# A change to a kernel

A Trainium2 kernel in raw Bass. Each change is traced through the code before it is run; then its result is given, and at the end why.

## The inputs

From the reference program:

~~~python
kernel_name = 'mk_adaln_attn_ffn_d1_seqx_r4_b85a25'
~~~

The reference program's inputs, by name, type and shape:

~~~text
x: float32 [64, 64, 512]
itok_B_1_198: int32 [64]
itok_B_0_6: int32 [64]
L0_cond_weights: float32 [200, 64, 64]
L0_attn_Wq: float32 [512, 512]
L0_attn_bq: float32 [512]
L0_attn_Wk: float32 [512, 256]
L0_attn_bk: float32 [256]
L0_attn_Wv: float32 [512, 256]
L0_attn_bv: float32 [256]
L0_attn_Wo: float32 [512, 512]
L0_attn_bo: float32 [512]
L0_attn_Wr: float32 [512, 16]
L0_attn_br: float32 [16]
L0_cond2_W: float32 [512, 512]
L0_cond2_A: float32 [8, 16, 512]
L0_cond2_Bm: float32 [8, 512, 16]
L0_cond2_scalings: float32 [8]
L0_ffn_gate_W_packed: int32 [4096, 256]
L0_ffn_gate_scales: float32 [4096, 16]
L0_ffn_up_W_packed: int32 [4096, 256]
L0_ffn_up_scales: float32 [4096, 16]
L0_ffn_down_W_packed: int32 [512, 2048]
L0_ffn_down_scales: float32 [512, 128]
~~~

## The kernel

This version passes the check below. Parts that the changes do not touch are left out, as marked.

~~~python
from contextlib import ExitStack
import numpy as np
import concourse.bass as bass
from concourse import mybir
F32 = mybir.dt.float32
F32R = mybir.dt.float32r
I32 = mybir.dt.int32
U32 = mybir.dt.uint32
BF16 = mybir.dt.bfloat16
ALU = mybir.AluOpType
ACT = mybir.ActivationFunctionType
AX_X = mybir.AxisListType.X
# ... lines 13 to 16 left out
TOK = 256
# ... lines 18 to 24 left out
HI, LO = 0, 1
THREE = [(HI, HI), (HI, LO), (LO, HI)]
def build(nc, a, out):
    B, C, D = a["x"].shape
    NCP = a["gate_packed"].shape[0]
    KC = D // P
    NB = TOK // C
    NP = NB // 2
    NT = B // NB
# ... lines 34 to 39 left out
    HALF = TILE // 2
    TOPK = C // 2
    MIXES = 4
    assert D == TILE and C == 64 and KC == 4 and NS == 4 and NQ == 4 and NF == 8 and NG == 8 and NCP == 16 and NT == 2 * NF
# ... lines 44 to 49 left out
    x_v = a["x"].rearrange("(t q b) c d -> t (b c) q d", q=NP, b=2)
    x1_v = out.rearrange("(t q b) c d -> t (b c) q d", q=NP, b=2)
    out_tiles = out.rearrange("(t e q b) c d -> t (b c) (e q) d", e=2, q=2, b=2)
    cond_rows = a["cond_weights"].rearrange("s c d -> (s c) d")
    with ExitStack() as ctx:
        def sem(name):
            return ctx.enter_context(nc.semaphore(name))
# ... lines 57 to 68 left out
        with ExitStack() as token_stage:
            sb = sb_in(token_stage)
            ps = ps_in(token_stage)
            wq = sb("wq", [P, 2, KC, 512], F32R)
            wk = sb("wk", [P, 2, KC, 256], F32R)
            wv = sb("wv", [P, 2, KC, 256], F32R)
            k_diagonal = sb("k_diagonal", [P, 2, NB, 2, 4, C], F32R)
            x_in = sb("x_in", [P, 2, NP, D], F32)
            wo = sb("wo", [P, 2, KC, 512], F32R)
            with ExitStack() as staging:
                w_stage = sb_in(staging)("w_stage", [P, 2, KC, 512], F32)
                wa_stage = sb_in(staging)("wa_stage", [P, KC, P], F32)
                wb_stage = sb_in(staging)("wb_stage", [P, D], F32)
                batch_rows_f = sb_in(staging)("batch_rows_f", [2 * NB, NB, P], F32)
            probs = sb("probs", [P, NP, KV_HEADS, 2, C], F32)
            probsT = sb("probsT", [P, KV_HEADS, P], F32)
            attnT = sb("attnT", [P, 2, KC, P], F32R)
            x1T = sb("x1T", [P, 2, KC, TOK], F32R)
            hs = sb("hs", [P, 2, KC, TOK], F32R)
            q_parts = sb("q_parts", [P, 2, 2, NB, 2, C], F32R)
            w2 = sb("w2", [P, 2, KC, 512], F32R)
            wr = sb("wr", [P, 2, KC, HEADS], F32R)
            wa = sb("wa", [P, 2, KC, P], F32R)
# ... lines 92 to 107 left out
            mix = sb("mix", [P, MIXES, NP, C], F32)
            mix_tile = sb("mix_tile", [P, 2, NP, 2, C], F32)
            x1 = sb("x1", [P, NP, D], F32)
# ... lines 111 to 115 left out
            rope_in = sb("rope_in", [P, 2, 2, TOK], F32)
            rope_sin = sb("rope_sin", [P, 2, TOK], F32)
            v_sb = sb("v_sb", [P, NP, KV_HEADS, HD], F32)
            row_max = sb("row_max", [P, NP, 2, KV_HEADS], F32)
            row_sum = sb("row_sum", [P, NP, 2, KV_HEADS], F32)
            row_inv = sb("row_inv", [P, NP, 2, KV_HEADS], F32)
            xa = sb("xa", [P, TOK], F32)
            z_sb = xa[0:HEADS, :]
            k_whole = sb("k_whole", [P, 2, TOK], F32R)
            xa_parts = sb("xa_parts", [P, 2, TOK], F32R)
            h_mats = sb("h_mats", [P, 2, NM + 1, P], F32)
            h_out = sb("h_out", [P, NM, 2, P], F32R)
            proj = [ps(f"proj{i}", [P, 512], F32) for i in range(2)]
            scores = [ps(f"scores{q}", [P, 2, KV_HEADS, C], F32) for q in range(NP)]
# ... lines 130 to 135 stand in the diff
            gu_slot = [sb(f"gu_slot{j}", [P, NM, 2, 256], F32R) for j in range(2)]
            first_tile = sb("h_in0", [P, NM, 2, 2, HALF], F32R)
            gu_slot += [sb(f"gu_slot{j}", [P, NM, 2, 256], F32R) for j in range(2, NS)]
            copy_p1 = sb("copy_p1", [P, HALF], F32)
            copy_p6 = sb("copy_p6", [P, HALF], F32)
            copy_p5 = sb("copy_p5", [P, HALF], F32)
            gate_val = sb("gate_val", [P, 2, 2, HALF], F32)
            up_val = sb("up_val", [P, 2, HALF], F32)
# ... lines 144 to 156 left out
        cond_row_ready = sem("cond_row_ready")
        mix_ld = [sem(f"mix_ld{n}") for n in range(MIXES)]
        raw_ld = [sem(f"raw_ld{n}") for n in range(4)]
        raw_hi, raw_lo = sem("raw_hi"), sem("raw_lo")
        mix_cleared, mix_ready = sem("mix_cleared"), sem("mix_ready")
        scores_full, pv_step = sem("scores_full"), sem("pv_step")
        x_ld = [sem("x_ld0"), sem("x_ld1")]
# ... lines 164 to 169 stand in the diff
        k_cleared, k_hi, k_lo, k_ready = sem("k_cleared"), sem("k_hi"), sem("k_lo"), sem("k_ready")
        q_hi, q_ready = sem("q_hi"), [sem("q_ready0"), sem("q_ready1")]
        scores_max, scores_used = sem("scores_max"), sem("scores_used")
        exp_done, sum_step, probs_ready = sem("exp_done"), sem("sum_step"), sem("probs_ready")
        pT_full, pT_used = sem("pT_full"), sem("pT_used")
        pv_full, pv_hi, pv_used = sem("pv_full"), sem("pv_hi"), sem("pv_used")
        turn_full, turn_hi, turn_used = sem("turn_full"), sem("turn_hi"), sem("turn_used")
# ... lines 177 to 191 left out
        acc_stored = [sem("acc_stored0"), sem("acc_stored1")]
        p1_full, p2_full, p6_full, p7_full = sem("p1_full"), sem("p2_full"), sem("p6_full"), sem("p7_full")
        p5_full, p3_full, p4_full = sem("p5_full"), sem("p3_full"), sem("p4_full")
        p1_copied, p6_copied, p5_copied = sem("p1_copied"), sem("p6_copied"), sem("p5_copied")
        gate_first, gate_second, up_first, up_second = sem("gate_first"), sem("gate_second"), sem("up_first"), sem("up_second")
        down_done, down_full, acc_added = sem("down_done"), sem("down_full"), sem("acc_added")
        sq_done, gin_done, tanh_done, gval_done = sem("sq_done"), sem("gin_done"), sem("tanh_done"), sem("gval_done")
# ... lines 199 to 206 stand in the diff
        PRIMED = 1
        AHEAD, BEHIND = "ahead", "behind"
        def uses_before(it, name):
            bank = BANK[name]
            def count(names):
                return sum(BANK[x] == bank for x in names)
            if isinstance(it, str) and it == AHEAD:
                return count(HEAD[:HEAD.index(name)])
            before = USES[:USES.index(name)]
            if isinstance(it, int) and it == 0:
                return count(HEAD) + count([x for x in before if x not in TAIL])
            start = count(HEAD) - count(TAIL)
            if isinstance(it, str) and it == BEHIND:
                return start + (NT - 1) * count(USES) + count(TAIL) + count(BODY) + count(TAIL[:TAIL.index(name)])
            if isinstance(it, int) and it == NT - 1:
                return start + it * count(USES) + count([x for x in before if x not in HEAD])
            return start + it * count(USES) + count(before)
        def full_wait(eng, it, name):
            eng.wait_ge(proj_full[BANK[name]], uses_before(it, name) + 1)
            return proj[BANK[name]]
        def evacuated(eng, it, name):
            eng.wait_ge(proj_free[BANK[name]], uses_before(it, name) + 1 + PRIMED)
# ... lines 229 to 235 left out
        def raw_views(j):
            _, parts, cols, n = RAW[j]
            if cols is None:
                return stages[n][:], parts[:, HI, :], parts[:, LO, :]
            return stages[n][:, :, 0:cols], parts[:, HI], parts[:, LO]
        EARLY = 3
        SLOTS = [2 if t < 2 else 1 for t in range(NT)]
        UNITS = [[divmod(u, 6) for u in range(sum(SLOTS[:t]), sum(SLOTS[:t + 1]))] for t in range(NT)]
# ... lines 244 to 248 left out
        DQ = 8
# ... lines 250 to 259 left out
        def _(sp):
            sp.sem_inc(x1_stored, PRIMED)
# ... lines 262 to 284 left out
            def route(it, t):
                evacuated(sp, it, "z")
# ... lines 287 to 302 left out
            def iteration(t):
# ... lines 304 to 315 left out
                evacuated(sp, t, "o0")
                passed()
                evacuated(sp, t, "o1")
# ... lines 319 to 334 left out
            route(AHEAD, 0)
# ... lines 336 to 340 left out
            evacuated(sp, NT - 2, "q3")
            weights_stored(1)
            load_gate_up(0, 0)
            sp.wait_ge(scores_full, NT * NP)
# ... lines 345 to 353 left out
            evacuated(sp, BEHIND, "h3")
# ... lines 355 to 360 left out
            sp.wait_ge(x1_stored, NT * 16 + PRIMED)
# ... lines 362 to 431 left out
        def _(pool):
# ... lines 433 to 448 left out
            def gather(t):
                if t >= MIXES:
                    pool.wait_ge(mix_ready, (t - MIXES + 1) * 2)
                for q in range(NP):
                    pair = t * NP + q
# ... lines 454 to 459 left out
            def split_store(c, n, step, src, parts, dst, order="p n u h -> p n u h"):
# ... lines 461 to 466 left out
                pool.tensor_copy(parts[:, :, HI, :], src).then_inc(w_step, 1)
                pool.wait_ge(w_step, step + 1)
                pool.tensor_tensor(parts[:, :, LO, :], src, parts[:, :, HI, :].bitcast(F32), ALU.subtract).then_inc(w_step, 1)
# ... lines 470 to 475 left out
            def scale_unit(c, k, last=False):
                row = ROW[k]
                s0 = c * WSTEPS + WSTEP[k]
                pool.wait_ge(dq_step, c * 6 * DQ + (k + 1) * DQ)
                pool.tensor_tensor(lut_v[:, row], lut_v[:, row], signed_scale[:].bitcast(F32), ALU.mult).then_inc(w_step, 1)
                if k < 3:
                    load_packed(c, k + 3)
                elif not last:
                    load_packed(c + 1, k - 3)
            def store_unit(c, k):
# ... lines 486 to 500 left out
                combine(s0 + 2, s2, s1, a11, ALU.subtract)
                split_store(c, n0 + 1, s0 + 3, lut_v[:, THIRD_ROW], w_parts[:, 1], w_scr[c, chunk, :, W_S1:W_S2 + 1])
                combine(s0 + 5, a21, a11, a21, ALU.subtract)
                split_store(c, n0 + 2, s0 + 6, lut_v[:, UP_ROW], w_parts[:, 0], w_scr[c, chunk, :, W_S3:W_A22 + 1])
                combine(s0 + 8, a12, a12, s2, ALU.subtract)
                split_store(c, n0 + 3, s0 + 9, lut_v[:, GATE_ROW, 1:2], w_parts[:, 1, 0:1], w_scr[c, chunk, :, W_S4:W_S4 + 1])
            def k_low(t):
                pool.wait_ge(k_hi, t + 1)
                pool.tensor_tensor(rope_in[:, 0], rope_in[:, 0], k_whole[:].bitcast(F32), ALU.subtract).then_inc(k_lo, 1)
            def q_low(t):
                pool.wait_ge(q_hi, t * 2 + 1)
                pool.tensor_tensor(q_parts[:, LO, 0].rearrange("p b r c -> p r b c"), rope_in[:, 1].rearrange("p r (b c) -> p r b c", c=C),
                                   q_parts[:, HI, 0].rearrange("p b r c -> p r b c").bitcast(F32), ALU.subtract).then_inc(q_ready[0], 1)
            def spread(it, t, c):
                s0 = (t * 2 + c) * 4
                m = h_mats[:, c]
                evacuated(pool, it, f"h{2 * c}")
                passed()
                evacuated(pool, it, f"h{2 * c + 1}")
                passed()
                pool.tensor_tensor(m[:, H_T1], m[:, H_B12], m[:, H_B11], ALU.subtract).then_inc(h_combined, 1)
                pool.tensor_tensor(m[:, H_T3], m[:, H_B22], m[:, H_B12], ALU.subtract).then_inc(h_combined, 1)
                pool.wait_ge(h_combined, s0 + 1)
                pool.tensor_tensor(m[:, H_T2], m[:, H_B22], m[:, H_T1], ALU.subtract).then_inc(h_combined, 1)
                pool.wait_ge(h_combined, s0 + 3)
                pool.tensor_tensor(m[:, H_T4], m[:, H_B21], m[:, H_T2], ALU.subtract).then_inc(h_combined, 1)
            def iteration(t):
                pool.wait_ge(x1_stored, t * 16 + PRIMED)
                passed()
                pool.wait_ge(turn_used, t * NP + PRIMED)
                passed()
                for q in range(NP):
                    ins = pool.tensor_tensor(x1[:, q, :], x_in[:, t % 2, q, :], bo[:], ALU.add)
                ins.then_inc(residual_ready, 1)
                if t > 0:
# ... lines 536 to 544 stand in the diff
                    store_unit(*UNITS[t][0])
                    scale_unit(*UNITS[t][1])
                if t > 0:
                    spread(t, t - 1, 1)
                if t < NT - 1:
                    q_low(t + 1)
            pool.wait_ge(const_ld, N_CONST * 16)
            pool.wait_ge(x_ld[0], 16)
# ... lines 553 to 555 left out
            q_low(0)
# ... lines 557 to 562 left out
            store_unit(*UNITS[NT - 1][-1])
            with pool.Fori(EARLY, NCP - 1) as c:
                for k in range(6):
                    scale_unit(c, k)
                    store_unit(c, k)
            for k in range(6):
                scale_unit(NCP - 1, k, last=True)
# ... lines 570 to 573 left out
        def _(pe):
            def passed():
                pe.sem_inc(pe_passed, 1)
            def ready(it, name):
                pe.wait_ge(proj_free[BANK[name]], uses_before(it, name) + PRIMED)
                return proj[BANK[name]], proj_full[BANK[name]]
            def products(out_ap, pairs, start=True, stop=True):
                for n, (lhsT, rhs) in enumerate(pairs):
                    ins = pe.matmul(out_ap, lhsT, rhs, start=(start and n == 0), stop=(stop and n == len(pairs) - 1))
                return ins
            def mixing(it, t, tt, par, chunks):
# ... lines 585 to 599 stand in the diff
                n = int(name[1])
                products(bank[:, 0:TOK], [(w[:, i, c, n * P:(n + 1) * P], hs[:, j, c, :]) for c in range(KC) for i, j in THREE]).then_inc(done, 1)
            def value(it, q):
                bank, done = ready(it, f"v{q}")
                products(bank[:, 0:256], [(hs[:, i, c, q * P:(q + 1) * P], wv[:, j, c, :]) for c in range(KC) for i, j in THREE]).then_inc(done, 1)
            def score(t, q):
                if not (isinstance(t, int) and t == 0):
                    pe.wait_ge(pT_used, (t - 1) * NP + q + 1)
# ... lines 608 to 610 left out
                for b in range(2):
                    for gc in range(2):
                        for i, j in THREE:
                            ins = pe.matmul(scores[q][:, b, 4 * gc:4 * gc + 4, :].rearrange("p g c -> p (g c)"),
# ... lines 615 to 617 left out
                ins.then_inc(scores_full, 1)
            def turn_probs(t, q):
                pe.wait_ge(probs_ready, t * NP + q + 1)
                for g in range(KV_HEADS):
                    ins = pe.transpose(pT[q][:, g, :], probs[:, q, g].rearrange("p b c -> p (b c)"), identity[:])
                ins.then_inc(pT_full, 1)
            def attend(it, t, q):
                pe.wait_ge(pT_used, t * NP + q + 1)
                pe.wait_ge(pv_used, t * NP + q + PRIMED)
                evacuated(pe, it, f"v{q}")
                passed()
                for b in range(2):
                    if b == 1:
                        pe.wait_ge(pv_step, t * NP + q + 1)
                        passed()
                    rows = slice(b * C, (b + 1) * C)
                    for g in range(KV_HEADS):
                        gc, i = g // 4, g % 4
                        ins = pe.matmul(pv[32 * i:32 * i + 32, gc, :, b, :], v_sb[rows, q, g, :], probsT[rows, g, :],
                                        start=True, stop=True, tile_position=(b * C, 32 * i))
                    ins.then_inc(pv_step if b == 0 else pv_full, 1)
            def turn_rows(it, t, q):
                evacuated(pe, it, f"o{q}")
                pe.wait_ge(turn_used, t * NP + q + PRIMED)
                for c in range(KC):
                    ins = pe.transpose(turn[:, c, :], x1[:, q, c * P:(c + 1) * P], identity[:])
                ins.then_inc(turn_full, 1)
            def out_proj(it, t, q):
                bank, done = ready(it, f"o{q}")
                pe.wait_ge(pv_used, t * NP + q + 1 + PRIMED)
                products(bank[:], [(attnT[:, i, c, :], wo[:, j, c, :]) for c in range(KC) for i, j in THREE]).then_inc(done, 1)
            def adapter_ranks(it, t):
                bank, done = ready(it, "xa")
                pe.wait_ge(turn_used, (t + 1) * NP + PRIMED)
                products(bank[:, 0:TOK], [(wa[:, i, c, :], x1T[:, j, c, :]) for c in range(KC) for i, j in THREE]).then_inc(done, 1)
            def hidden_main(it, n):
                bank, done = ready(it, f"h{n}")
                products(bank[:, 0:TOK], [(w2[:, i, c, n * P:(n + 1) * P], x1T[:, j, c, :]) for c in range(KC) for i, j in THREE], stop=False)
            def hidden_adapter(n):
                products(proj[BANK[f"h{n}"]][:, 0:TOK], [(wb[:, i, n * P:(n + 1) * P], xa_parts[:, j, :]) for i, j in THREE],
                         start=False).then_inc(proj_full[BANK[f"h{n}"]], 1)
# ... lines 659 to 661 left out
                pe.wait_ge(xa_lo, t + 1)
                hidden_adapter(0)
                hidden_adapter(1)
            def hidden_rest(it):
                for n in (2, 3):
                    hidden_main(it, n)
                    hidden_adapter(n)
            def iteration(t, par, tt_next, do_tail=True, do_head=True):
# ... lines 670 to 677 stand in the diff
                    pe.wait_ge(half, t + 1)
                score(t, 0)
                if do_tail:
                    adapter_ranks(it, t - 1)
                score(t, 1)
                if do_tail:
# ... lines 684 to 694 stand in the diff
                if do_tail:
                    hidden_rest(it)
                if not do_tail:
                    pe.wait_ge(raw_lo, SPLIT["wo"])
                out_proj(it, t, 0)
                attend(it, t, 1)
                if do_head:
                    for n in range(4):
# ... lines 703 to 713 stand in the diff
            pe.wait_ge(raw_lo, SPLIT["wq"])
            for name in ("q0", "q1", "q2", "q3"):
                project(AHEAD, name, wq)
            iteration(0, 0, 0, do_tail=False)
            pe.wait_ge(raw_lo, len(RAW))
            for t in range(1, NT - 1):
                iteration(t, t % 2, (t + 1) // 2)
            iteration(NT - 1, 1, 0, do_head=False)
# ... lines 722 to 724 left out
            def product(bank, j, par, w, h, start=True):
                pairs = [(gu_slot[j][:, w, u, c * P:(c + 1) * P], h_in[par][:, h, c, v, :]) for c in range(2) for u, v in THREE]
                for n, (lhsT, rhs) in enumerate(pairs):
                    ins = pe.matmul(bank[:, 0:HALF], lhsT, rhs, start=(start and n == 0), stop=(n == len(pairs) - 1), skip_group_check=True)
                return ins
            def down_piece(i, j, tc, first=False):
                if j == 0 and not first:
                    pe.wait_ge(acc_added, (i - 1) * NQ + tc + 1)
                for m, (u, v) in enumerate(THREE):
                    ins = pe.matmul(down[tc][:].rearrange("p (k h) -> p k h", k=2), inter_parts[:, j % 2, u, tc * P:(tc + 1) * P], d_slot[j][:, :, v, :],
                                    start=(j == 0 and m == 0), stop=(j == NS - 1 and m == 2))
                if j == NS - 1:
                    ins.then_inc(down_full, 1)
                elif tc == NQ - 1:
                    ins.then_inc(down_done, 1)
            def ffn_step(g, pair, par, j, first=False):
# ... lines 741 to 743 left out
                do_down = j >= 2 or not first
                first_down = first and j >= 2
# ... lines 746 to 748 left out
                if j >= 2 or not first:
                    pe.wait_ge(gate_second, n - 1)
                product(bank_a[j % 2], j, par, W_A11, H_B11).then_inc(p1_full, 1)
                if j >= 1 or not first:
# ... lines 753 to 761 left out
                if j >= 1 or not first:
# ... lines 763 to 779 left out
            for j in range(NS):
                if j == 2:
                    for name in ("h2", "h3"):
                        evacuated(pe, BEHIND, name)
                ffn_step(0, 0, 0, j, first=True)
# ... lines 785 to 798 left out
        def _(act):
            def split(j):
                stage, hi, lo = raw_views(j)
                act.wait_ge(raw_ld[RAW[j][3]], (len(stage_uses(j)) + 1) * 16)
                act.activation(hi, stage, ACT.Copy).then_inc(raw_hi, 1)
            def mix_diagonal(t, par):
                act.wait_ge(mix_ld[t % MIXES], (t // MIXES + 1) * NP * 16)
# ... lines 806 to 814 stand in the diff
                act.activation(z_sb, bank[0:HEADS, 0:TOK], ACT.Identity, bias=br[:, 0:1]).then_inc(proj_free[BANK["z"]], 1)
            def rope_bias(it, t, c):
                name = ROPE[c]
                bank = full_wait(act, it, name)
                bias = bk[:, c:c + 1] if c < 2 else bq[:, c - 2:c - 1]
                if c >= 4:
                    act.wait_ge(k_ready, t + 1)
                act.activation(rope_in[:, c // 2 % 2, c % 2, :], bank[:, 0:TOK], ACT.Identity, bias=bias).then_inc(proj_free[BANK[name]], 1)
            def k_high(t):
                act.wait_ge(rope_done, t * 3 + 1)
                act.activation(k_whole[:], rope_in[:, 0], ACT.Copy).then_inc(k_hi, 1)
            def k_place(t):
                act.wait_ge(k_hi, t + 1)
                for part, src in ((HI, k_whole), (LO, rope_in[:, 0])):
                    if part == LO:
                        act.wait_ge(k_lo, t + 1)
                    for i in range(4):
                        rows = slice(32 * i, 32 * i + 32)
                        ins = act.activation(k_diagonal[rows, part, :, :, i, :], src[rows].rearrange("p k (b c) -> p b k c", c=C), ACT.Copy)
                ins.then_inc(k_ready, 1)
            def q_high(t, gc):
                act.wait_ge(rope_done, t * 3 + gc + 2)
                act.activation(q_parts[:, HI, gc].rearrange("p b r c -> p r b c"), rope_in[:, 1 - gc].rearrange("p r (b c) -> p r b c", c=C),
                               ACT.Copy).then_inc(q_hi, 1)
            def exp(t, q):
                act.wait_ge(scores_used, t * NP + q + 1)
                act.activation(probs[:, q], probs[:, q], ACT.Exp, scale=ATT_SCALE).then_inc(exp_done, 1)
            def probs_turned(t, q):
                act.wait_ge(pT_full, t * NP + q + 1)
                act.activation(probsT[:], pT[q], ACT.Copy).then_inc(pT_used, 1)
            def heads_high(t, q):
                act.wait_ge(pv_full, t * NP + q + 1)
                act.activation(attnT[:, HI].rearrange("p k n -> p (k n)"), pv[:].rearrange("p g r b c -> p (g r b c)"), ACT.Copy).then_inc(pv_hi, 1)
            def rows_high(t, q):
                act.wait_ge(turn_full, t * NP + q + 1)
                act.activation(x1T[:, HI, :, q * P:(q + 1) * P], turn[:], ACT.Copy).then_inc(turn_hi, 1)
            def ranks(it):
                evacuated(act, it, "xa")
                act.activation(xa_parts[:, HI, :], xa[:], ACT.Copy).then_inc(xa_hi, 1)
            def hidden(it, t, n):
                bank = full_wait(act, it, f"h{n}")
# ... lines 856 to 859 left out
                act.activation(dst, bank[:, 0:TOK].rearrange("p (q c) -> p q c", q=NP), ACT.Copy).then_inc(proj_free[BANK[f"h{n}"]], 1)
            def hidden_high(t, c):
# ... lines 862 to 866 left out
                act.activation(h_out[:, :, HI, :], h_mats[:, c, 0:NM, :], ACT.Copy).then_inc(h_hi, 1)
            def iteration(t, par, do_tail=True, do_head=True):
                it = t
                if do_head:
                    mix_diagonal(t + 1, 1 - par)
                exp(t, 0)
                if do_tail:
                    ranks(it)
                    hidden(it, t - 1, 0)
# ... lines 876 to 885 stand in the diff
                    rope_bias(it, t + 1, 0)
                    rope_bias(it, t + 1, 1)
                probs_turned(t, 1)
                if do_tail:
                    hidden_high(t - 1, 0)
                    hidden(it, t - 1, 2)
                if do_head:
                    k_high(t + 1)
                if do_tail:
                    hidden(it, t - 1, 3)
                if do_head:
                    k_place(t + 1)
                heads_high(t, 1)
# ... lines 899 to 909 stand in the diff
            split(1)
            act.wait_ge(mix_cleared, 1)
# ... lines 912 to 918 stand in the diff
            rope_bias(AHEAD, 0, 0)
            rope_bias(AHEAD, 0, 1)
            split(5)
            act.wait_ge(k_cleared, 1)
            k_high(0)
            rope_bias(AHEAD, 0, 2)
            rope_bias(AHEAD, 0, 3)
            k_place(0)
            q_high(0, 0)
            rope_bias(AHEAD, 0, 4)
            rope_bias(AHEAD, 0, 5)
            split(6)
            q_high(0, 1)
# ... lines 932 to 935 left out
            iteration(NT - 1, 1, do_head=False)
            ranks(BEHIND)
            for n in range(KC):
# ... lines 939 to 946 left out
            def inter_high(n, b):
                act.wait_ge(inter_done, n + 1)
                act.activation(inter_parts[:, b, HI, :], inter[:].rearrange("p q c -> p (q c)"), ACT.Copy).then_inc(inter_hi, 1)
# ... lines 950 to 954 left out
            def ffn_tile(i, first=False):
                for j in range(NS):
                    b, n = j % 2, i * NS + j
                    started = j > 0 or not first
# ... lines 959 to 961 left out
                    act.activation(copy_p1[:], bank_a[b][:, 0:HALF], ACT.Copy).then_inc(p1_copied, 1)
# ... lines 963 to 967 left out
                    act.activation(copy_p6[:], bank_a[b][:, 0:HALF], ACT.Copy).then_inc(p6_copied, 1)
                    if started:
                        if j == 3 or not first:
                            parts_free(i, j)
                        inter_high(n - 1, 1 - b)
                    if first and j < 2:
# ... lines 974 to 977 left out
                    act.activation(copy_p5[:], bank_a[b][:, 0:HALF], ACT.Copy).then_inc(p5_copied, 1)
                    act.wait_ge(p3_full, n + 1)
                    act.activation(gate_val[:, b, 1, :], bank_a[b][:, 0:HALF], ACT.Copy).then_inc(gate_second, 1)
            ffn_tile(0, first=True)
# ... lines 982 to 989 left out
        def _(dve):
            for q in (*proj_free, pv_used, turn_used):
                dve.sem_inc(q, PRIMED)
# ... lines 993 to 997 left out
            def dequantise(c, k, first, last):
                b = k % 3
                base = (c * 6 + k) * DQ
                start = isinstance(c, int) and c == 0
                for o in range(first, last):
                    if o == 0:
                        dve.wait_ge(packed_ld[b], packed_count(c, k))
                        if k > 0 or not start:
                            dve.wait_ge(dq_step, base)
                        dve.tensor_scalar(magnitude[:, 0], packed[:, b, :], 0, 7, ALU.logical_shift_right, ALU.bitwise_and).then_inc(dq_step, 1)
                    elif o == 1:
                        dve.tensor_scalar(magnitude[:, 1], packed[:, b, :], 4, 7, ALU.logical_shift_right, ALU.bitwise_and).then_inc(dq_step, 1)
                    elif o == 2:
                        if k > 0:
                            dve.wait_ge(w_step, c * WSTEPS + WSTEP[k - 1] + 1)
                        elif not start:
                            dve.wait_ge(w_step, c * WSTEPS - WSTEPS + WSTEP[5] + 1)
                        dve.tensor_scalar(signed_scale[:, 0], packed[:, b, :], 28, -2 ** 31, ALU.logical_shift_left, ALU.bitwise_and).then_inc(dq_step, 1)
                    elif o == 3:
                        dve.tensor_scalar(signed_scale[:, 1], packed[:, b, :], 24, -2 ** 31, ALU.logical_shift_left, ALU.bitwise_and).then_inc(dq_step, 1)
                    elif o == 4:
                        dve.wait_ge(dq_step, base + 2)
                        dve.tensor_scalar(lut_line[:], magnitude[:], 2.0, -8.0, ALU.mult, ALU.add).then_inc(dq_step, 1)
                    elif o == 5:
                        dve.wait_ge(dq_step, base + 4)
                        dve.tensor_tensor(signed_scale[:], signed_scale[:], scales[:, b, :].bitcast(I32).unsqueeze(1).to_broadcast([P, 2, 256]),
                                          ALU.bitwise_xor).then_inc(dq_step, 1)
                    elif o == 6:
                        dve.wait_ge(dq_step, base + 5)
                        dve.scalar_tensor_tensor(lut_line[:], magnitude[:], -2.0, lut_line[:], ALU.add, ALU.max).then_inc(dq_step, 1)
                    else:
                        dve.wait_ge(dq_step, base + 7)
                        if k == 0 and not start:
                            dve.wait_ge(w_step, c * WSTEPS)
                        elif k == 1:
                            dve.wait_ge(w_step, c * WSTEPS + WSTEP[1])
                        elif k >= 4:
                            dve.wait_ge(w_step, c * WSTEPS + WSTEP[4])
                        dve.scalar_tensor_tensor(lut_v[:, ROW[k]], magnitude[:], 0.5, lut_line[:], ALU.mult, ALU.max).then_inc(dq_step, 1)
            def split(j):
                stage, hi, lo = raw_views(j)
                dve.wait_ge(raw_hi, j + 1)
# ... lines 1040 to 1049 stand in the diff
                    return buf.rearrange("p k (b c) -> p (k b) c", c=C)
                s0 = (t * 3 + n) * 3
                if not (isinstance(t, int) and t == 0 and n == 0):
                    dve.wait_ge(rope_done, t * 3 + n)
                    passed()
                for c in (2 * n, 2 * n + 1):
                    evacuated(dve, it, ROPE[c])
                    passed()
                dve.stream_shuffle(rope_sin[:], values, [(i + HD // 2) % HD for i in range(HD)]).then_inc(rope_step, 1)
                dve.wait_ge(rope_step, s0 + 1)
                dve.tensor_tensor(by_position(values), by_position(values), cos[:].unsqueeze(1).to_broadcast([P, 2 * NB, C]), ALU.mult).then_inc(rope_step, 1)
                dve.tensor_tensor(by_position(rope_sin[:]), by_position(rope_sin[:]), sin[:].unsqueeze(1).to_broadcast([P, 2 * NB, C]), ALU.mult).then_inc(rope_step, 1)
                dve.wait_ge(rope_step, s0 + 3)
                dve.tensor_tensor(values, values, rope_sin[:], ALU.add).then_inc(rope_done, 1)
            def q_low(t):
                dve.wait_ge(q_hi, t * 2 + 2)
                dve.tensor_tensor(q_parts[:, LO, 1].rearrange("p b r c -> p r b c"), rope_in[:, 0].rearrange("p r (b c) -> p r b c", c=C),
                                  q_parts[:, HI, 1].rearrange("p b r c -> p r b c").bitcast(F32), ALU.subtract).then_inc(q_ready[1], 1)
# ... lines 1068 to 1081 left out
            def value(it, q):
                bank = full_wait(dve, it, f"v{q}")
                dve.tensor_tensor(v_sb[:, q].rearrange("p g d -> p (g d)"), bank[:, 0:256], bv[:], ALU.add).then_inc(proj_free[BANK[f"v{q}"]], 1)
            def softmax_shift(t, q):
                dve.wait_ge(scores_full, t * NP + q + 1)
                dve.tensor_reduce(row_max[:, q], scores[q][:], AX_X, ALU.max).then_inc(scores_max, 1)
                dve.wait_ge(scores_max, t * NP + q + 1)
                dve.tensor_tensor(probs[:, q].rearrange("p g b c -> p b g c"), scores[q][:],
                                  row_max[:, q].unsqueeze(3).to_broadcast([P, 2, KV_HEADS, C]), ALU.subtract).then_inc(scores_used, 1)
            def softmax_sum(t, q):
                dve.wait_ge(exp_done, t * NP + q + 1)
                dve.tensor_reduce(row_sum[:, q], probs[:, q].rearrange("p g b c -> p b g c"), AX_X, ALU.add).then_inc(sum_step, 1)
                dve.wait_ge(sum_step, (t * NP + q) * 2 + 1)
                dve.reciprocal(row_inv[:, q], row_sum[:, q]).then_inc(sum_step, 1)
            def normalise(t, q):
                dve.wait_ge(sum_step, (t * NP + q) * 2 + 2)
                pr = probs[:, q].rearrange("p g b c -> p b g c")
                dve.tensor_tensor(pr, pr, row_inv[:, q].unsqueeze(3).to_broadcast([P, 2, KV_HEADS, C]), ALU.mult).then_inc(probs_ready, 1)
            def heads_low(t, q):
                dve.wait_ge(pv_hi, t * NP + q + 1)
                dve.tensor_tensor(attnT[:, LO].rearrange("p k n -> p (k n)"), pv[:].rearrange("p g r b c -> p (g r b c)"),
                                  attnT[:, HI].rearrange("p k n -> p (k n)").bitcast(F32), ALU.subtract).then_inc(pv_used, 1)
            def rows_low(t, q):
                dve.wait_ge(turn_hi, t * NP + q + 1)
                hi, lo = (x1T[:, u, :, q * P:(q + 1) * P] for u in (HI, LO))
                dve.tensor_tensor(lo, turn[:], hi.bitcast(F32), ALU.subtract).then_inc(turn_used, 1)
            def add_residual(it, t, q):
                bank = full_wait(dve, it, f"o{q}")
                if q == 0:
                    dve.wait_ge(residual_ready, t + 1)
                dve.tensor_tensor(x1[:, q, :], bank[:], x1[:, q, :], ALU.add).then_inc(proj_free[BANK[f"o{q}"]], 1)
            def mask_ranks(it, t):
                bank = full_wait(dve, it, "xa")
                dve.tensor_tensor(xa[:].rearrange("p (b c) -> p b c", c=C), bank[:, 0:TOK].rearrange("p (b c) -> p b c", c=C),
                                  adapter_mask[:, bass.ds(t * NB, NB)].unsqueeze(2).to_broadcast([P, NB, C]), ALU.mult).then_inc(proj_free[BANK["xa"]], 1)
            def ranks_low(t):
                dve.wait_ge(xa_hi, t + 1)
                dve.tensor_tensor(xa_parts[:, LO, :], xa[:], xa_parts[:, HI, :].bitcast(F32), ALU.subtract).then_inc(xa_lo, 1)
            def hidden_low(t, c):
                dve.wait_ge(h_hi, t * 2 + c + 1)
                dve.tensor_tensor(h_out[:, :, LO, :], h_mats[:, c, 0:NM, :], h_out[:, :, HI, :].bitcast(F32), ALU.subtract).then_inc(h_lo, 1)
            def iteration(t, do_tail=True, do_head=True):
                it = t
                first, second = UNITS[t][0], (UNITS[t] + [None])[1]
                value(it, 0)
                value(it, 1)
                softmax_shift(t, 0)
                dequantise(*first, 0, 4)
                if do_tail:
                    mask_ranks(it, t - 1)
                softmax_sum(t, 0)
                if do_tail:
                    ranks_low(t - 1)
# ... lines 1135 to 1147 stand in the diff
                    rope(it, t + 1, 0)
                if do_tail:
                    hidden_low(t - 1, 0)
                if second is not None:
                    dequantise(*second, 4, DQ)
                add_residual(it, t, 0)
                if do_head:
                    top_keys(t + 1)
# ... lines 1156 to 1168 stand in the diff
            dve.wait_ge(const_ld, N_CONST * 16)
            dve.tensor_copy(batch_rows[:], batch_rows_f[:])
            dve.tensor_scalar(adapter_mask[:], adapter_of[:], columns[:, 1:2], adapter_scale[:, 0:1],
                              ALU.is_equal, ALU.mult).then_inc(const_made, 1)
            mixed(0, range(KC))
            split(4)
            rope(AHEAD, 0, 0)
            split(5)
            rope(AHEAD, 0, 1)
            top_keys(0)
            rope(AHEAD, 0, 2)
            split(6)
            q_low(0)
            split(7)
            iteration(0, do_tail=False)
            for t in range(1, NT - 1):
                iteration(t)
            iteration(NT - 1, do_head=False)
# ... lines 1187 to 1205 left out
            def inter_low(n, b):
                dve.wait_ge(inter_hi, n + 1)
                dve.tensor_tensor(inter_parts[:, b, LO, :], inter[:].rearrange("p q c -> p (q c)"), inter_parts[:, b, HI, :].bitcast(F32), ALU.subtract) \
# ... lines 1209 to 1220 left out
            def ffn_tile(pair, par, first=False, block_c=None, turn=0):
                i = pair * 2 + par
                o = turn * PER_TILE
                def dequantised(o, count):
                    if block_c is not None:
                        dequantise(block_c, o // DQ, o % DQ, o % DQ + count)
                    return o + count
                for j in range(NS):
                    b, n = j % 2, i * NS + j
                    started = j > 0 or not first
# ... lines 1231 to 1236 left out
                    if j == 2 and not first:
# ... lines 1238 to 1241 left out
                    if first and j < 2:
                        hidden_low(NT - 1, j)
                    up_from_s3(n)
                    if j == 1 and not first:
                        add_down(i - 1, 1 - par, pair + par, (0, 1))
                    o = dequantised(o, OPS[j][1])
            def four_tiles(quarter, block_c=None, first=False):
                for r in range(4):
                    ffn_tile(quarter * 2 + r // 2, r % 2, first=(first and r == 0), block_c=block_c, turn=r)
            assert 4 * PER_TILE == 6 * DQ
            four_tiles(0, block_c=EARLY, first=True)
# ... lines 1253 to 1270 left out
def kernel(**inputs):
# ... lines 1272 to 1278 left out
    B, C, D = x.shape
    MLP = get("L0_ffn_gate_W_packed").shape[0]
    NCP = MLP // 256
    NB = TOK // C
# ... lines 1283 to 1343 left out
~~~

## The check

Each version is built for the chip and then run in the instruction-level simulator with its race detector on. The run must end, and the outputs must be finite and agree with the reference within bounds. A version can fail by a data race, a semaphore race, a deadlock, NaN or inf, wrong values, a read of memory that it has not written, or a refusal by the build. The simulator fills memory that was never written with NaN and refuses most reads of bytes that still belong to an earlier tile. The race detector takes semaphore waits and drains, with what follows from them, as order. Queue order serves between TensorE's matmuls and transposes, except in the row-tile case below; on another engine it does not order a compute instruction's write after an earlier compute instruction's read, whatever the distance. It also counts as data races, when nothing orders them, two engines on one PSUM bank and 32-partition quadrant, reads included; two matmuls from different row tiles of one tiling mode into one bank and quadrant; and two Pool instructions in which different Q7 cores both read or both write the same 16 partitions, the cores being counted from each operand's start partition. A wait on an engine's compute instruction covers its earlier compute instructions. Most reads of SBUF or PSUM bytes last written under another tensor's name are refused, padding included.

## Change 1, to the kernel above

~~~diff
--- before.py
+++ after.py
@@ -130,6 +130,7 @@
             pT = [bank[:].rearrange("p b (h e) c -> p (b h) (e c)", e=2) for bank in scores]
             pv = ps("pv", [P, 2, 2, 2, C], F32)
             turn = ps("turn", [P, KC, P], F32)
+            hs_bank = turn[:].rearrange("p k n -> p (k n)")
         with ExitStack() as ffn_stage:
             sb = sb_in(ffn_stage)
             ps = ps_in(ffn_stage)
@@ -164,6 +165,7 @@
         proj_full = [sem("proj_full0"), sem("proj_full1")]
         proj_free = [sem("proj_free0"), sem("proj_free1")]
         hs_hi = sem("hs_hi")
+        mix_full, mix_used = sem("mix_full"), sem("mix_used")
         z_stored, z_ld = sem("z_stored"), sem("z_ld")
         topk_step, bias_ready, bias_stored, bias_ld = sem("topk_step"), sem("bias_ready"), sem("bias_stored"), sem("bias_ld")
         rope_step, rope_done = sem("rope_step"), sem("rope_done")
@@ -199,8 +201,8 @@
         inter_done, inter_hi, inter_ready = sem("inter_done"), sem("inter_hi"), sem("inter_ready")
         TAIL = ["xa", "h0", "h1", "h2", "h3"]
         BODY = ["v0", "v1", "o0", "o1"]
-        HEAD = ["hs0", "hs1", "hs2", "hs3", "z", "k0", "k1", "q0", "q1", "q2", "q3"]
-        USES = ["v0", "v1", "xa", "h0", "h1", "hs0", "hs1", "hs2", "hs3", "z", "k0", "k1", "h2", "h3", "o0",
+        HEAD = ["hs0", "hs1", "z", "k0", "k1", "q0", "q1", "q2", "q3"]
+        USES = ["v0", "v1", "xa", "h0", "h1", "hs0", "hs1", "z", "k0", "k1", "h2", "h3", "o0",
                 "q0", "q1", "q2", "q3", "o1"]
         BANK = {name: n % 2 for n, name in enumerate(USES)}
         ROPE = ("k0", "k1", "q0", "q1", "q2", "q3")
@@ -536,9 +538,9 @@
                     store_unit(*UNITS[t - 1][-1])
                 if t + MIXES < NT:
                     gather(t + MIXES)
-                scale_unit(*UNITS[t][0])
                 if t > 0:
                     spread(t, t - 1, 0)
+                scale_unit(*UNITS[t][0])
                 if t < NT - 1:
                     k_low(t + 1)
                 if len(UNITS[t]) > 1:
@@ -585,15 +587,19 @@
                 pe.wait_ge(x_ld[par], (tt + 1) * 16)
                 pe.wait_ge(mix_ready, t * 2 + 2)
                 for c in chunks:
-                    bank, done = ready(it, f"hs{c}")
+                    if c < 2:
+                        bank, done = ready(it, f"hs{c}")
+                    else:
+                        pe.wait_ge(turn_used, max(t - 1, 0) * NP + PRIMED)
+                        bank, done = hs_bank[:, (c - 2) * TOK:(c - 1) * TOK], mix_full
                     for q in range(NP):
                         ins = pe.matmul(bank[:, q * P:(q + 1) * P], x_in[:, par, q, c * P:(c + 1) * P],
                                         mix_tile[:, par, q].rearrange("p b c -> p (b c)"), start=True, stop=True)
-                    ins.then_inc(done, 1)
-            def routing(it):
+                    if c != 2:
+                        ins.then_inc(done, 1)
+            def routing(it, t):
                 bank, done = ready(it, "z")
-                evacuated(pe, it, "hs2")
-                evacuated(pe, it, "hs3")
+                pe.wait_ge(mix_used, t * 2 + 2)
                 products(bank[0:HEADS, 0:TOK], [(wr[:, i, c, :], hs[:, j, c, :]) for c in range(KC) for i, j in THREE]).then_inc(done, 1)
             def project(it, name, w):
                 bank, done = ready(it, name)
@@ -670,8 +676,8 @@
                 it = t
                 if not do_tail:
                     pe.wait_ge(raw_lo, SPLIT["wv"])
-                value(it, 0)
-                value(it, 1)
+                    value(it, 0)
+                    value(it, 1)
                 pe.wait_ge(bias_ld, (t + 1) * 16)
                 pe.wait_ge(k_ready, t + 1)
                 for half in q_ready:
@@ -684,11 +690,10 @@
                     hidden_first(it, t - 1)
                 turn_probs(t, 0)
                 if do_head:
-                    mixing(it, t + 1, tt_next, 1 - par, (0, 1))
+                    mixing(it, t + 1, tt_next, 1 - par, range(KC))
                 attend(it, t, 0)
                 if do_head:
-                    mixing(it, t + 1, tt_next, 1 - par, (2, 3))
-                    routing(it)
+                    routing(it, t + 1)
                     project(it, "k0", wk)
                     project(it, "k1", wk)
                 turn_probs(t, 1)
@@ -703,11 +708,15 @@
                         project(it, f"q{n}", wq)
                 turn_rows(it, t, 0)
                 out_proj(it, t, 1)
+                if do_head:
+                    value(it + 1, 0)
                 turn_rows(it, t, 1)
+                if do_head:
+                    value(it + 1, 1)
             mixing(AHEAD, 0, 0, 0, range(KC))
             pe.wait_ge(const_made, 1)
             pe.wait_ge(raw_lo, SPLIT["wr"])
-            routing(AHEAD)
+            routing(AHEAD, 0)
             pe.wait_ge(raw_lo, SPLIT["wk"])
             for name in ("k0", "k1"):
                 project(AHEAD, name, wk)
@@ -806,9 +815,13 @@
                 for b in range(2):
                     rows = slice(b * C, (b + 1) * C)
                     act.activation(mix_tile[rows, par, :, b, :], mix[rows, t % MIXES, :, :], ACT.Copy).then_inc(mix_ready, 1)
-            def mixed(it, chunks):
+            def mixed(it, t, chunks):
                 for c in chunks:
-                    bank = full_wait(act, it, f"hs{c}")
+                    if c < 2:
+                        bank = full_wait(act, it, f"hs{c}")
+                    else:
+                        act.wait_ge(mix_full, t + 1)
+                        bank = hs_bank[:, (c - 2) * TOK:(c - 1) * TOK]
                     act.activation(hs[:, HI, c, :], bank[:, 0:TOK], ACT.Copy).then_inc(hs_hi, 1)
             def logits(it):
                 bank = full_wait(act, it, "z")
@@ -876,10 +889,8 @@
                     hidden(it, t - 1, 1)
                 probs_turned(t, 0)
                 if do_head:
-                    mixed(it, (0, 1))
+                    mixed(it, t + 1, range(KC))
                 exp(t, 1)
-                if do_head:
-                    mixed(it, (2, 3))
                 heads_high(t, 0)
                 if do_head:
                     logits(it)
@@ -899,11 +910,12 @@
                 if do_head:
                     for n in (2, 3, 4, 5):
                         rope_bias(it, t + 1, n)
+                rows_high(t, 0)
+                if do_head:
+                    q_high(t + 1, 0)
                 if do_tail:
                     hidden_high(t - 1, 1)
-                rows_high(t, 0)
-                if do_head:
-                    q_high(t + 1, 0)
+                if do_head:
                     q_high(t + 1, 1)
                 rows_high(t, 1)
             split(0)
@@ -912,7 +924,7 @@
             mix_diagonal(0, 0)
             split(2)
             split(3)
-            mixed(AHEAD, range(KC))
+            mixed(AHEAD, 0, range(KC))
             act.wait_ge(const_ld, N_CONST * 16)
             logits(AHEAD)
             split(4)
@@ -1040,10 +1052,10 @@
                 dve.tensor_tensor(lo, stage, hi.bitcast(F32), ALU.subtract).then_inc(raw_lo, 1)
             def mixed(t, chunks):
                 for c in chunks:
-                    name = f"hs{c}"
+                    bank, used = (proj[BANK[f"hs{c}"]][:, 0:TOK], proj_free[BANK[f"hs{c}"]]) if c < 2 else \
+                                 (hs_bank[:, (c - 2) * TOK:(c - 1) * TOK], mix_used)
                     dve.wait_ge(hs_hi, t * KC + c + 1)
-                    dve.tensor_tensor(hs[:, LO, c, :], proj[BANK[name]][:, 0:TOK], hs[:, HI, c, :].bitcast(F32), ALU.subtract) \
-                       .then_inc(proj_free[BANK[name]], 1)
+                    dve.tensor_tensor(hs[:, LO, c, :], bank, hs[:, HI, c, :].bitcast(F32), ALU.subtract).then_inc(used, 1)
             def rope(it, t, n):
                 values = rope_in[:, n % 2]
                 def by_position(buf):
@@ -1135,13 +1147,12 @@
                 normalise(t, 0)
                 softmax_shift(t, 1)
                 if do_head:
-                    mixed(t + 1, (0, 1))
-                dequantise(*first, 4, DQ)
-                if do_head:
-                    mixed(t + 1, (2, 3))
+                    mixed(t + 1, range(KC))
+                dequantise(*first, 4, DQ - 2)
                 softmax_sum(t, 1)
                 normalise(t, 1)
                 heads_low(t, 0)
+                dequantise(*first, DQ - 2, DQ)
                 if second is not None:
                     dequantise(*second, 0, 4)
                 if do_head:
@@ -1156,13 +1167,13 @@
                 heads_low(t, 1)
                 if do_head:
                     rope(it, t + 1, 1)
+                    rope(it, t + 1, 2)
+                add_residual(it, t, 1)
+                rows_low(t, 0)
+                if do_head:
+                    q_low(t + 1)
                 if do_tail:
                     hidden_low(t - 1, 1)
-                rows_low(t, 0)
-                add_residual(it, t, 1)
-                if do_head:
-                    rope(it, t + 1, 2)
-                    q_low(t + 1)
                 rows_low(t, 1)
             for j in range(4):
                 split(j)
~~~

### Trace

1. Hunks in order.
- `hs_bank`: a flat view of PSUM tensor `turn`.
- New semaphores `mix_full`, `mix_used`.
- `hs2`, `hs3` leave HEAD and USES; touches `BANK`, `uses_before`.
- Pool: `scale_unit` moves after `spread(t, t - 1, 0)`.
- PE `mixing`: chunks 2, 3 go to `hs_bank` behind a `turn_used` wait; `routing` waits on `mix_used`.
- PE: `value(it + 1, q)` moves to the end of the previous iteration; one `mixing` call for four chunks.
- ACT `mixed`: waits `mix_full`, reads `hs_bank`; `rows_high`, `q_high`, `hidden_high` reordered.
- DVE `mixed`: reads `hs_bank`, increments `mix_used`; `dequantise` split; tail reordered.

2. Shape and banks. `turn` is [128, 4, 128] fp32, 2048 bytes a partition, one bank. Chunk 2 takes columns 0:256, chunk 3 256:512. It is a view, so the tensor name is unchanged. Each matmul has `start=True, stop=True`, so nothing accumulates. Two adjacent names leave USES, so parity holds: z 1, k0 0, k1 1, h2 0, h3 1, o0 0, q0 1, q1 0, q2 1, q3 0, o1 1. 18 names, 9 per bank.

3. Counts for the moved `value`. PE order of `proj` uses stays cyclic: ..., q3, o1, v0, v1, xa. HEAD gives bank 0: hs0, k0, q1, q3 (4); bank 1: hs0 and hs1 are indices 5, 6, so hs0 is bank 1 and hs1 bank 0. Corrected: bank 0 has hs1, k0, q1, q3 (4); bank 1 has hs0, z, k1, q0, q2 (5). TAIL: xa 0, h0 1, h1 0, h2 0, h3 1, so 3 and 2. `uses_before(1, "v0")` = 4 − 3 + 9 = 10. Actual: 4 ahead, then iteration 0 has 9 − 3 = 6, total 10. For v1: 5 − 2 + 9 = 12; actual 5 + 7 = 12. For `it + 1 = NT - 1` the `before` list is empty or ["v0"], giving start + 15·9 on each bank. The counts agree.

4. Is `hs` still intact for `value(it + 1)`? It reads `hs` of t+1, complete since `routing` waited `mix_used` ≥ 2(t+1)+2 (four LO writes precede on DVE). The next overwrite, ACT `mixed(t + 2)`, waits on the `mixing` matmuls issued later on PE, which covers the earlier `value`. Ordered.

5. `v_sb` overwrite: DVE `value(t+1, q)` waits on PE's `value`, issued after `attend(t, 1)`. Covered by `full_wait`.

6. Writes into `turn` by `mixing(t + 1)` in PE iteration T, so t = T+1. The wait is `turn_used` ≥ max(T, 0)·2 + 1. `rows_low` increments twice an iteration, so T = 0 needs 1 (primed), T = 5 needs 11, that is all `rows_low` up to (4, 1); T = 14 needs 29. `rows_low(T-1, 1)` waited on `turn_hi`, covering ACT's `rows_high`. The previous `hs_bank` readers are covered by `routing`'s `mix_used` wait in iteration T−1. AHEAD: t = 0 waits 1; then iteration 0 writes after `routing(AHEAD, 0)` waited `mix_used` ≥ 2. Closed.

7. `turn_rows(T, 0)` overwrites `turn`. `routing(it, T+1)` earlier on PE waited `mix_used` ≥ 2T+4: AHEAD gives 2, iteration T adds 2 more each, total 2(T+1)+2. Exact. For T = 15 no mixing runs. Closed.

8. PE against ACT on the bank. `if c != 2: ins.then_inc(done, 1)` raises `mix_full` once, after chunk 3's last matmul. ACT waits `mix_full` ≥ t+1: 1 ahead, 2 in iteration 0, 16 in iteration 14. Both chunks are written before ACT reads either.

9. ACT against DVE on the bank. ACT `mixed` issues, for t = 0:
- c = 2: `act.activation(hs[:, HI, c, :], bank[:, 0:TOK], ACT.Copy).then_inc(hs_hi, 1)`, reading `turn` columns 0:256, `hs_hi` becomes 3;
- c = 3: wait `mix_full` ≥ 1, already met, then a read of columns 256:512, `hs_hi` becomes 4.

DVE `mixed` for c = 2 does `dve.wait_ge(hs_hi, t * KC + c + 1)`, which is 3, then reads `hs_bank[:, 0:256]` over all 128 partitions. Is that read ordered against ACT's c = 3 read of the same bank? The wait on 3 covers only ACT's c = 2 copy and earlier ones. ACT's c = 3 copy waits on nothing from DVE: `mix_used` is waited on only by PE. In the old code hs2 and hs3 sat in different `proj` banks, so ACT on one and DVE on the other never met. Now both are in one bank and all four quadrants. The Trainium skill, page "PSUM — Partial Sum Buffer", states that a ScalarE read and a VectorE read on one bank and quadrant collide even at disjoint columns. The check counts such a pair as a data race, reads included. Could DVE already know of `hs_hi` = 4 by another path? In the prologue its earlier printed waits are `raw_hi` for `split(0..3)`, which ACT issues before `mixed`, `const_ld`, and `hs_hi` ≥ 1, 2. None follows ACT's c = 3. The pair is unordered in the prologue call `mixed(0, range(KC))` and in every iteration with a head.

10. Could a deadlock come before that? In the prologue PE waits on `x_ld`, `mix_ready` ≥ 2, primed `proj_free` and primed `turn_used`; ACT's `mix_diagonal(0, 0)` precedes. All are met, so the prologue `mixed` is reached.

11. Later reorders, briefly. DVE step 7 of `dequantise(*first, 6, 8)` waits on `w_step` from earlier units' stores; Pool's `store_unit(*UNITS[t - 1][-1])` comes first in its iteration. `spread(t, t-1, 0)` needs h0, h1 evacuated by ACT early in the iteration, then `scale_unit` waits for that dequantise, and `k_low` follows `k_hi`, from `rope(…, 0)` after it on DVE. No cycle. DVE `rope(t+1, 2)` needs q2, q3 from ACT's `rope_bias`, issued before `rows_high(t, 0)`; `rope_bias` c ≥ 4 needs `k_ready`, earlier on ACT. `add_residual(t, 1)` needs o1, after `turn_rows(t, 0)` on PE, which needs o0 and `rows_low(t-1, 1)`. PE `value(t+1, 1)` needs o1 freed, `turn_rows(t, 1)` needs `rows_low(t, 0)`; both come in that order on DVE. The waits inside `hidden_high` are left out, so its move is not traced.

12. Weighing. Counts, overwrites of `turn` and queue cycles close. The one fault is in step 9: ACT's read of chunk 3 and DVE's read of chunk 2 share the `turn` bank with no semaphore between them. The missing order holds on every schedule and is met in the prologue, before any reordered tail code runs. The forecast is a data race, a PSUM bank conflict on `turn`.

Verdict before the run: it fails with a data race (chance of passing: 4 in 100).

### Result

The version failed with a data race.

~~~text
PsumBankConflict: PSUM bank conflict (core 0): DVE READ(turn) and the earlier Activation READ(turn) both use PSUM bank 7, partitions 0-31, and nothing orders them: the earlier instruction is Activation instruction #10 and engine DVE is only synchronized with Activation instructions through #9.
Prior Instruction I-9664 : ACT Activation wait:S[mix_full]>=1 out=[dt.float32r@hs_set+768:[[2048, 128], [1, 256]]] in=[dt.float32@turn_set+256:[[512, 128], [1, 256]], 0, 1, 0] func=ActivationFunctionType.Copy  update:S[hs_hi]++1
Current Instruction I-11111 : DVE TensorTensor wait:S[hs_hi]>=3 out=[dt.float32r@hs_set+1536:[[2048, 128], [1, 256]]] in=[dt.float32@turn_set:[[512, 128], [1, 256]], dt.float32@hs_set+512:[[2048, 128], [1, 256]]] op=AluOpType.subtract  update:S[mix_used]++1
~~~

## Trying a fix

Step 9 found this fault. DVE's `TensorTensor` (`hs_hi` >= 3, chunk 2) knows Activation through #9; the chunk 3 read of PSUM bank 7 is #10. The shared bank needs DVE to wait for `t * KC + KC` before either half; no new semaphore is required.

~~~diff
--- before.py
+++ after.py
@@ -1055,5 +1055,5 @@
                     bank, used = (proj[BANK[f"hs{c}"]][:, 0:TOK], proj_free[BANK[f"hs{c}"]]) if c < 2 else \
                                  (hs_bank[:, (c - 2) * TOK:(c - 1) * TOK], mix_used)
-                    dve.wait_ge(hs_hi, t * KC + c + 1)
+                    dve.wait_ge(hs_hi, t * KC + (c + 1 if c < 2 else KC))
                     dve.tensor_tensor(hs[:, LO, c, :], bank, hs[:, HI, c, :].bitcast(F32), ALU.subtract).then_inc(used, 1)
             def rope(it, t, n):
~~~

With `hs_hi` at `t * KC + 4`, both ACT reads of `hs_bank` precede both DVE reads. ACT next touches `turn` behind PE, which waits on `mix_used` first. ACT's chunk 3 copy needs `mix_full`, and PE's mixing needs no `mix_used`, so no cycle forms. Chunks 0 and 1 keep separate banks and their old waits. The remaining risk is a hidden fault in the reordered tail or in left-out waits; the printed ones close. Chance of passing: 86 in 100.

The patched version passed the check.

The run confirms that the four-count wait removes the conflict and that nothing else in the change fails the check; the patched version was not run on a chip. The patch cures the fault. It gives up DVE's chunk 2 subtraction beside ACT's chunk 3 copy, an overlap that one bank does not allow; chunks 0 and 1 keep theirs. The forecast's remark on left-out waits rested on lines not shown. The words "needs DVE to wait" are too strong: a wait by ACT before its chunk 3 copy, for DVE's chunk 2 subtraction through `mix_used`, would also order this pair (not run).

## Why change 1 failed

The deciding rule is stated by the check and by the Trainium skill, page "PSUM — Partial Sum Buffer": two engines on one bank and quadrant collide, read against read and at disjoint columns included. Before the change `hs2` and `hs3` had different `BANK` values, so a wait for the same chunk was enough. By that page, where the two reads overlap on a chip, the run ends with status 1004 and the reads mostly return wrong data (not run).

The trace in hindsight. The forecast before the first run was right, and step 9 decided it. One false statement stands in step 3, "bank 0: hs0, k0, q1, q3"; `hs0` is index 5 of USES, bank 1, and the step corrects it at once. Its counts 10 and 12 recount correctly. Step 11 rested on left-out lines for `hidden_high` and `store_unit`. It also says that Pool's `store_unit(*UNITS[t - 1][-1])` comes first in its iteration; the printed residual adds and their waits on `x1_stored` and `turn_used` come before it, which does not bear on the verdict. The patched version keeps those reorders and the moved `value`, so that doubt closes for the simulator. The trace named no second fault, and the run of the patched version showed none.

To carry over. When a change puts data that used separate PSUM banks into one bank, check that any two accesses to one bank and quadrant by different engines, reads included, are ordered by waits in one direction or the other, and not only those on the same columns.
